# A change to a kernel

A Trainium2 kernel in raw Bass. Each change is traced through the code before it is run; then its result is given, and at the end why.

## The inputs

From the reference program:

~~~python
kernel_name = 'mk_seq_postln_d1_jaxref_r8_bbe017'
_drawn_inputs = setup_inputs
def setup_inputs(seed: int=0):
    np.random.seed(seed)
    _w = jnp.asarray
    def _L0_attn_setup():
        import jax, jax.numpy as jnp
        import numpy as np
        B, L, D_IN, D_OUT, H = (4, 256, 128, 128, 16)
        DH = D_OUT // H
        EPS = 1e-06
        def _rmsnorm(x, w):
            var = jnp.mean(jnp.square(x), axis=-1, keepdims=True)
            return x * jax.lax.rsqrt(var + EPS) * w
        key = jax.random.key(seed)
        ks = jax.random.split(key, 12)
        s_in = 1.0 / np.sqrt(D_IN)
        s_out = 1.0 / np.sqrt(D_OUT)
        return {'x': jax.random.normal(ks[0], (B, L, D_IN), jnp.float32), 'Wq': jax.random.normal(ks[1], (D_OUT, D_IN), jnp.float32) * s_in, 'Wk': jax.random.normal(ks[2], (D_OUT, D_IN), jnp.float32) * s_in, 'Wv': jax.random.normal(ks[3], (D_OUT, D_IN), jnp.float32) * s_in, 'Wg': jax.random.normal(ks[4], (D_OUT, D_IN), jnp.float32) * s_in, 'Wb': jax.random.normal(ks[5], (D_OUT, D_IN), jnp.float32) * s_in, 'Wa': jax.random.normal(ks[6], (H, D_IN), jnp.float32) * s_in, 'dt_bias': jnp.ones((H,), jnp.float32), 'A_log': jnp.log(jax.random.uniform(ks[7], (H,), jnp.float32, 0.001, 16.0)), 'norm_w': jnp.ones((DH,), jnp.float32), 'Wo': jax.random.normal(ks[8], (D_OUT, D_OUT), jnp.float32) * s_out, 'bo': jnp.zeros((D_OUT,), jnp.float32)}
    _L0_attn_in = _L0_attn_setup()
    def _L0_ffn_setup():
        import jax, jax.numpy as jnp
        import numpy as np
        S, B, H, I, E = (64, 2, 128, 352, 8)
        key = jax.random.key(seed)
        ks = jax.random.split(key, 5)
        return {'hidden_states': jax.random.normal(ks[0], (S, B, H), dtype=jnp.float32), 'router_w': jax.random.normal(ks[1], (E, H), dtype=jnp.float32) * 0.02, 'gate_w': jax.random.normal(ks[2], (E, I, H), dtype=jnp.float32) * 0.02, 'up_w': jax.random.normal(ks[3], (E, I, H), dtype=jnp.float32) * 0.02, 'down_w': jax.random.normal(ks[4], (E, H, I), dtype=jnp.float32) * 0.02}
    _L0_ffn_in = _L0_ffn_setup()
    _d = {'L0_attn_x': _L0_attn_in['x'], 'L0_attn_Wq': _L0_attn_in['Wq'], 'L0_attn_Wk': _L0_attn_in['Wk'], 'L0_attn_Wv': _L0_attn_in['Wv'], 'L0_attn_Wg': _L0_attn_in['Wg'], 'L0_attn_Wb': _L0_attn_in['Wb'], 'L0_attn_Wa': _L0_attn_in['Wa'], 'L0_attn_dt_bias': _L0_attn_in['dt_bias'], 'L0_attn_A_log': _L0_attn_in['A_log'], 'L0_attn_norm_w': _L0_attn_in['norm_w'], 'L0_attn_Wo': _L0_attn_in['Wo'], 'L0_attn_bo': _L0_attn_in['bo'], 'L0_ffn_router_w': _L0_ffn_in['router_w'], 'L0_ffn_gate_w': _L0_ffn_in['gate_w'], 'L0_ffn_up_w': _L0_ffn_in['up_w'], 'L0_ffn_down_w': _L0_ffn_in['down_w']}
    _x0 = _d['L0_attn_x']
    _d['L0_attn_x'] = jax.random.normal(jax.random.fold_in(jax.random.key(seed), 1), (16, 512, 128), dtype=_x0.dtype)
    del _x0
    return _d
def setup_inputs(seed=0):
    import zlib
    import numpy as np
    out = dict(_drawn_inputs(seed))
    spreads = {'L0_attn_dt_bias': (1.0, 0.6), 'L0_attn_norm_w': (1.0, 0.2), 'L0_attn_bo': (0.0, 0.1)}
    factors = {'L0_ffn_router_w': 6.232,
     'L0_ffn_gate_w': 5.903,
     'L0_ffn_up_w': 5.862,
     'L0_ffn_down_w': 5.863}
    for name, (base, spread) in spreads.items():
        noise = np.random.default_rng([zlib.crc32(name.encode()), seed]).standard_normal(out[name].shape)
        drawn = base * np.exp(spread * noise) if base else spread * noise
        out[name] = jnp.asarray(drawn.astype(out[name].dtype))
    for name, factor in factors.items():
        out[name] = (out[name] * factor).astype(out[name].dtype)
    return out
~~~

## The kernel

This version passes the check below. Parts that the changes do not touch are left out, as marked.

~~~python
from contextlib import ExitStack
import concourse.bass as bass
from concourse import mybir
F32 = mybir.dt.float32
I32 = mybir.dt.int32
ALU = mybir.AluOpType
ACT = mybir.ActivationFunctionType
AX = mybir.AxisListType.X
P = 128
NB, L, D = 16, 512, 128
H, DH = 16, 8
T, C = 32, 4
NW, NCH = L // T, T // C
# ... lines 14 to 16 left out
NT = NW * TW
E, I = 8, 352
# ... lines 19 to 21 left out
NF = NT + E - 1
# ... lines 23 to 31 left out
def block_kernel(nc, t):
    ctx = ExitStack()
    with ctx:
# ... lines 35 to 44 left out
        ident = sb("ident", [P, P])
# ... lines 46 to 51 left out
        neg_a = sb("neg_a", [P, 1])
# ... lines 53 to 59 left out
        logits = sb("logits", [P, NT, E])
# ... lines 61 to 83 left out
        def sa(name, shape):
            return att.enter_context(nc.sbuf_tensor(name, shape, F32))
        def two_a(name, shape):
            return [sa(f"{name}{n}", shape) for n in range(2)]
# ... lines 88 to 96 left out
        b_h = two_a("b_h", [P, DH * 2, C, NCH])
        kkqk = sa("kkqk", [P, DH, 320])
        u1, u2, u3 = (sa(f"u{n}", [P, DH * 2, C - n, NCH]) for n in (1, 2, 3))
        u_tmp = sa("u_tmp", [P, DH * 2, 2, NCH])
        v_h, k_gam, k_end, solve, q_gam = {}, {}, {}, {}, {}
        def of_block(n):
            k_gam[n] = sa(f"k_gam{n}", [P, NCH, 2, C, DH])
            k_end[n] = sa(f"k_end{n}", [P, NCH, 2, DH, C])
            solve[n] = sa(f"solve{n}", [P, NCH, DH * 2, C, C])
            q_gam[n] = sa(f"q_gam{n}", [P, NCH, DH, 2, C])
# ... lines 107 to 116 stand in the diff
        mix = sa("mix", [P, DH * 2, C, C])
        upd = sa("upd", [P, DH * 2 * DH, C + 1])
        x_res = sa("x_res", [P, WN])
        gate.update({n: sa(f"gate{n}", [P, WN]) for n in (0, 3, 4)})
        q_norm = [sa(f"q_norm{n}", [P, 2 * T]) for n in range(3)]
        qkd = two_a("qkd", [P, 160])
        s_keep = [sa(f"s_keep{n}", [P, DH, DH * 2]) for n in range(4)]
        d_keep = two_a("d_keep", [P, DH * 2, C, NCH])
        q_prod = two_a("q_prod", [P, DH, DH * 2, T // 2])
        y_prod = sa("y_prod", [P, 10 * DH * 2 * NCH])
# ... lines 127 to 133 left out
        psum = ctx.enter_context(nc.psum_tensor("banks", [P, 8, WN], F32))
        pb = [psum[:, n, :] for n in range(8)]
        chain_ps, y_ps, post_ps = pb[0:2], pb[2:4], pb[4]
        pre_ps = psum[:, 5:8, :]
        s_const, s_setup, s_neg_a = sem("s_const"), sem("s_setup"), sem("s_neg_a")
# ... lines 139 to 147 left out
        KEPT, EARLY = 21, 5
# ... lines 149 to 165 left out
        cand, before = (chain_ps[n][:, 2 * P:2 * P + TW * E].rearrange("p (t e) -> p t e", e=E) for n in range(2))
# ... lines 167 to 197 left out
        def table_a(eng, k):
            v = nc.vector
            shifted, whole, ends, past, coef_p = (tab[:, n, :] for n in range(5))
# ... lines 201 to 228 left out
        def first_part(eng):
            v, ends = nc.vector, tab[0:1, 2, :]
            eng.wait_ge(s_table_a, n_table_a)
            v.tensor_scalar(capped[:, 1:E + 1], ends, float(TA), None, ALU.min).then_inc(s_capped, 1)
# ... lines 233 to 332 left out
        def finish_sync(eng):
# ... lines 334 to 344 left out
            for n in range(NO):
                eng.wait_ge(s_scat[n], 16 * len(range(n, NF, NO)))
        def expert_turn(eng, tile):
            if tile < NF:
# ... lines 349 to 352 left out
                nc.tensor.transpose(turn_ps(tile)[:, 0:P], xs[tile % NR][:, 0:D], ident[:, :]).then_inc(s_xturn, 1)
# ... lines 354 to 384 left out
        def expert_turned(eng, tile):
            if tile < NF:
                after(eng, s_xturn, tile)
                after(eng, s_up, tile - NX)
                nc.scalar.activation(xs_t[tile % NX][:, :], turn_ps(tile)[:, 0:P], ACT.Copy).then_inc(s_xt, 1)
        def expert_square(eng, tile):
            if 0 <= tile < NF:
                after(eng, s_sum, tile)
                after(eng, s_var, tile - 2)
                nc.scalar.activation(res2_sq[tile % 2][:, :], res2[tile % NV][:, :], ACT.Square, scale=D ** -0.5,
                                     accum_out=var2[:, tile:tile + 1]).then_inc(s_var, 1)
        def expert_silu(eng, tile):
            if 0 <= tile < NF:
# ... lines 398 to 400 left out
        def expert_act(eng, step):
            expert_turned(eng, step + 3)
            expert_square(eng, step - 1)
# ... lines 404 to 410 stand in the diff
        def normed(step):
            if step < NORM:
                return 0
            if step <= last + 4:
                return min(step - 6, 2 * (step - NORM + 1))
            rooted = max([last] + [b for a, b in pairs + ends if b <= step - 2])
            return min(rooted, normed(step - 1) + 2)
# ... lines 418 to 437 left out
        def finish_act(eng):
            def norm(tile):
# ... lines 440 to 446 left out
                nc.scalar.activation(rows_out[tile % NO][:, :], res2[tile % NV][:, 0:D], ACT.Copy,
                                     scale=rstd2[:, tile:tile + 1]).then_inc(s_norm, 1)
            for step in range(ACT_TAIL, NF + 4):
                expert_act(eng, step)
                for tile in range(normed(step - 1), normed(step)):
                    norm(tile)
            assert normed(NF + 3) == NF
        def finish_pool(eng):
            past_end = eng.to_reg(NT * P - 1)
            def scatter(tile):
                after(eng, s_norm, tile)
                eng.indirect_dma_start(t["out"],
                                       bass.IndirectOffsetOnAxis(ap=xs[tile % NR][:, D:D + 1].bitcast(I32), axis=0),
                                       rows_out[tile % NO][:, :], None, bounds_check=past_end, oob_is_err=False) \
# ... lines 461 to 467 stand in the diff
                after(eng, s_var, b - 1)
                nc.gpsimd.tensor_tensor(rstd2[:, a:b], var2[:, a:b], minus_half[:, :].to_broadcast([P, b - a]), ALU.pow) \
                    .then_inc(s_rstd, 1)
            for tile in range(sent, NF):
                scatter(tile)
        def expert_sum(eng, tile):
            if 0 <= tile < NF:
                after(eng, s_down, tile)
                after(eng, s_norm, tile - NV)
                nc.vector.tensor_tensor(res2[tile % NV][:, 0:D], down_ps[tile % 2][:, 0:D], xs[tile % NR][:, 0:D], ALU.add) \
# ... lines 478 to 522 left out
        s_prod, s_read, s_mix, s_delta, s_upd, s_state = (
# ... lines 524 to 535 left out
            def step(self, label, win, ins):
                if self.dry:
                    self.steps.at[label, win] = len(self.steps.at) + 1
                else:
                    ins().then_inc(self.steps.sem, 1)
            def wait(self, steps, label, win):
                if not self.dry and (label, win) in steps.at:
                    self.eng.wait_ge(steps.sem, steps.at[label, win])
# ... lines 544 to 546 left out
            def wait_chunks(self, s, n):
                if not self.dry and n > 0:
                    self.eng.wait_ge(s, n)
        def pe_body(b):
            w, a, n, p, o = b.win, b.ahead, b.near, b.prv, b.old
            mm, tr = nc.tensor.matmul, nc.tensor.transpose
# ... lines 553 to 557 left out
            def project_heads(label, bank, win=a):
                out = bank[0:H, :].rearrange("p (b j c) -> p b c j", b=NB, j=C)
                x = x_ct[win % 2][:, :].rearrange("p (b c j) -> p b c j", b=NB, j=C)
                b.step(label, win, lambda: mm(out, w_a[:, :], x, start=True, stop=True))
            def k_norms(bank, win):
                b.step("nk", win, lambda: mm(bank, heads[:, :], k_sq[:, :], start=True, stop=True))
            def lag_sums(label, win, out, first, last):
                def go():
                    for d in range(DH):
                        i = mm(out[:, first:last], ident[:, :], kkqk[:, d, first:last], start=(d == 0), stop=(d == DH - 1))
                    if win == 0 and first:
                        for d in range(DH):
# ... lines 570 to 575 stand in the diff
                    b.eng.wait_ge(s_zero, 2)
                    for _ in range(3):
                        mm(chain_ps[1][:, 0:2 * P], no_token[:, 0:P], ctx_t[:, 0:2 * P], start=True, stop=True)
# ... lines 579 to 612 left out
            def y_chunks(win, m):
                out = y_slots(win)[:, :, 0:T // 2 - 1] if m == 0 else y_slots(win)[:, :, T // 2 - 1:T - 1]
                def go():
                    for d in range(DH):
                        i = mm(out, ident[:, :], q_prod[m][:, d, :, 1 - m:], start=(m == 0 and d == 0),
                               stop=(d == DH - 1), skip_group_check=True)
                    return i
                b.step(f"y{m}", win, go)
            def y_deltas():
                y = y_ps[p % 2].rearrange("p (n c j) -> p n j c", c=NCH, j=C)
                def go():
                    at = 0
                    for d in range(C - 1):
                        size = (C - 1 - d) * NCH
                        i = mm(y[:, :, d:C - 1, :], ident[:, :], y_prod[:, at:at + DH * 2 * size], start=False, stop=True,
                               skip_group_check=True)
                        at += DH * 2 * size
                    return i
                b.step("y", p, go)
            def residual(win):
                bank = post_ps
                def go():
                    mm(bank, ident[:, :], bias_o[:, :].unsqueeze(1).to_broadcast([P, TW, D]),
                       start=True, stop=False, skip_group_check=True)
                    for i in range(TW):
                        last = mm(bank[:, i * D:(i + 1) * D], x_res[:, i * P:(i + 1) * P], center[:, :],
                                  start=False, stop=False, skip_group_check=True)
                    return last
# ... lines 641 to 643 left out
                b.wait(act, "logits", win - 1)
                b.wait(dve, "ends", min(win - 1, NW - 5))
                b.step("res", win, go)
            def attention(win):
                bank = post_ps
                def go():
                    for i in range(TW):
                        last = mm(bank[:, i * D:(i + 1) * D], ctx_t[:, i * P:(i + 1) * P], w_o[:, :],
                                  start=False, stop=True, skip_group_check=True)
                    return last
                b.wait(pool, "ctx", win)
                b.step("attn", win, go)
            def turn(win):
                def go():
                    for i in range(TW):
                        last = tr(post_ps[:, i * P:(i + 1) * P], x1_all[:, win * TW + i, 0:D], ident[:, :])
                    return last
                b.wait(act, "x1_3", win)
                b.step("turn", win, go)
            def router(win):
                def go():
                    for i in range(TW):
                        last = mm(post_ps[:, i * E:(i + 1) * E], x1_ct[:, i, :], w_r[:, :], start=True, stop=True)
                    return last
                b.wait(act, "x1_ct", win)
                b.step("router", win, go)
            def count(r):
                out = count_of(r)
                def go():
                    hot = one_hot[:, :, :].rearrange("p t e -> p (t e)")
                    last = mm(out, below[:, :], hot, start=True, stop=False, skip_group_check=True)
                    for s in range(1, TW + 1):
                        last = mm(out[:, s * E:(TW + 1) * E], ones[:, :], hot[:, 0:(TW + 1 - s) * E],
                                  start=False, stop=(s == TW), skip_group_check=True)
                    return last
                b.wait(dve, "one_hot", r)
                b.step("count", r, go)
            def y_sums(win, out):
                def go():
                    for d in range(DH):
                        mm(out, ident[:, :], y_sq[:, d, :], start=(d == 0), stop=False)
                    return mm(out, ident[:, :], q_norm[win % 3][:, :], start=False, stop=True)
                b.wait(act, "y_sq", win)
                b.step("ms", win, go)
            def late_chunks(label, first, last):
                out = y_slots(w if b.last else p)[:, :, C * first - 1:C * last - 1]
                def go():
                    for d in range(DH):
                        i = mm(out, ident[:, :], q_prod[1][:, d, :, C * first - T // 2:C * last - T // 2], start=False,
                               stop=(d == DH - 1), skip_group_check=True)
                    return i
# ... lines 695 to 699 left out
            if b.last:
                residual(o)
                b.wait(pool, "q_prod7", p)
# ... lines 703 to 706 left out
                b.wait(dve, "qkd2", w)
# ... lines 708 to 732 left out
            if b.tail:
# ... lines 734 to 749 left out
                b.wait(dve, "ends", NW - 4)
# ... lines 751 to 773 left out
                b.wait(dve, "ends", NW - 3)
# ... lines 775 to 780 left out
                b.wait(dve, "ends", NW - 2)
                count(NW - 1)
                return
            if b.load:
# ... lines 785 to 790 left out
                if w:
                    b.wait(dve, "qkd2", a - 2)
# ... lines 793 to 795 left out
            if b.post:
                b.wait(pool, "q_prod7", p)
# ... lines 798 to 800 left out
            if b.load:
                if w == 0:
# ... lines 803 to 805 left out
                    lag_sums("kkqk", 0, pre_ps[:, 2, :], 96, 192)
                b.wait(act, "z_s", a)
                project("v", 2, zv_ps(a))
                b.wait(act, "tanh", a)
                project("k", 1, pre_ps[:, 0, :])
                project("q", 0, pre_ps[:, 1, :])
            if b.route:
                count(w - 3)
            if b.pre:
                b.wait(act, "v_s", a)
                b.wait(act, "q_sq", n)
                b.wait(pool, "qk2", n)
                b.wait(dve, "qkd2", n - 1)
                lag_sums("kkqk", n, pre_ps[:, 2, :], 0, 256)
            if b.load:
                b.wait(act, "kq_s", a)
                k_norms(pre_ps[:, 0, :], a)
            if b.post:
                b.wait(act, "kq_s", min(a, NW - 1))
                y_sums(p, pre_ps[:, 1, 0:2 * T])
# ... lines 826 to 831 left out
                b.wait(dve, "y_n7", w - 2)
                y_chunks(w, 0)
# ... lines 834 to 839 stand in the diff
            def keep(g):
                if g < 0 or g >= NW * NCH:
# ... lines 842 to 844 left out
                b.wait_chunks(s_upd, 2 * g + 2)
                b.wait(pool, f"q_prod{(g - 4) % NCH}", (g - 4) // NCH)
                b.step(f"s_keep{c}", win, lambda: A(s_keep[g % 4][:, :, :].rearrange("p d n -> p n d"),
                                                    bank[:, 0:P].rearrange("p (n d) -> p n d", d=DH), ACT.Copy))
# ... lines 849 to 865 left out
            def y_root():
                sums = pre_ps[:, 1 if p < NW - 2 else 2, 0:2 * T]
                b.wait(pe, "ms", p)
                b.wait(dve, "y_n7", p - 1)
                b.step("y_r0", p, lambda: A(y_rms[:, :], sums, ACT.Ln, scale=1.0 / DH))
                b.wait(act, "y_r0", p)
# ... lines 872 to 878 stand in the diff
                b.wait(act, "z_abs", win)
                b.step("z_exp", win, lambda: A(z_log[:, :], z_log[:, :], ACT.Exp, scale=-1.0))
# ... lines 881 to 894 stand in the diff
                b.step("q_sq", win, lambda: A(kkqk[:, :, 192:256] if win else y_sq[:, :, :],
                                              q_h[win % 2][:, :, :, :, :].rearrange("p d b j c -> p d (b j c)"), ACT.Square))
            def q_ends(win):
                b.wait(pool, "q_prod7", win - 2)
                b.step("q_raw", win, lambda: A(q_gam[win % 2][:, 1:NCH, :, :, 0].rearrange("p c d b -> p d b c"),
                                               q_h[win % 2][:, :, :, C - 1, 0:NCH - 1], ACT.Copy))
                to = q_gam[(win + 1) % 2][:, 0, :, :, 0] if win < NW - 1 else q_end[:, :, :]
                b.wait(pool, "q_prod0", win - 1)
                b.step("q_next", win, lambda: A(to, q_h[win % 2][:, :, :, C - 1, NCH - 1], ACT.Copy))
# ... lines 904 to 922 left out
            def x1(win):
# ... lines 924 to 928 left out
                for i in range(TW):
                    b.step(f"x1_{i}", win, lambda: A(x1_all[:, at + i, 0:D], post_ps[:, i * D:(i + 1) * D], ACT.Copy,
                                                     scale=rstd[:, i:i + 1]))
# ... lines 932 to 953 left out
            def start_up():
# ... lines 955 to 964 left out
                if not b.dry:
                    b.eng.wait_ge(s_head, 32)
                    A(neg_a[:, :], neg_a[:, :], ACT.Exp).then_inc(s_neg_a, 1)
# ... lines 968 to 981 left out
                if not b.dry:
                    nc.scalar.preload_act_table_set("natural_log_exp_and_others")
                    b.eng.wait_ge(s_setup, n_setup)
                    b.eng.wait_ge(s_neg_a, 1)
                    nc.scalar.mul(neg_a[:, :], neg_a[:, :], -1.0).then_inc(s_neg_a, 1)
# ... lines 987 to 1165 left out
        def pool_body(b):
            w, a, n, p, o = b.win, b.ahead, b.near, b.prv, b.old
            tt = nc.gpsimd.tensor_tensor
            def mul(label, win, out, x, y, op=ALU.mult):
                b.step(label, win, lambda: tt(out, x, y, op))
            def q_times_s(win, c):
# ... lines 1172 to 1181 left out
                s = s_keep[g % 4][:, :, :].rearrange("p d (e b) -> p d e b", b=2).unsqueeze(4).to_broadcast(shape)
                q = q_gam[win % 2][:, c, :, :, :].unsqueeze(2).to_broadcast(shape)
                at = c * C % (T // 2)
                mul(f"q_prod{c}", win, q_prod[c // 4][:, :, :, at:at + C].rearrange("p d (e b) j -> p d e b j", b=2), s, q)
            def context(o):
                b.wait_dma(s_yld, o + 1)
# ... lines 1188 to 1200 stand in the diff
                for d in range(C - 1):
                    size = (C - 1 - d) * NCH
                    mul(f"qk{d}", win, kkqk[:, :, at:at + 2 * size].rearrange("p d (b n) -> p d b n", b=2),
                        qh[:, :, :, d:C - 1, :].rearrange("p d b j c -> p d b (j c)"),
                        kh[:, :, :, 0:C - 1 - d, :].rearrange("p d b j c -> p d b (j c)"))
                    at += 2 * size
            def norm_root(win):
                b.wait(act, "ln_ln", win)
                mul("ln_r", win, rstd[:, :], rstd[:, :], minus_half[:, :].to_broadcast([P, TW]), ALU.pow)
# ... lines 1210 to 1213 left out
            def y_lags():
                b.wait(act, f"d_keep{NCH - 1}", p)
                b.wait(dve, "qkd2", p)
                b.wait(pe, "y", p - 1)
                at, from_q = 0, 0
                for d in range(C - 1):
                    size = (C - 1 - d) * NCH
                    shape = [P, DH, 2, size]
                    mul(f"y_prod{d}", p, y_prod[:, at:at + DH * 2 * size].rearrange("p (e b n) -> p e b n", e=DH, b=2),
                        d_keep[p % 2][:, :, 0:C - 1 - d, :].rearrange("p (e b) j c -> p e b (j c)", b=2),
                        qkd[p % 2][:, from_q:from_q + 2 * size].rearrange("p (b n) -> p b n", b=2).unsqueeze(1)
                        .to_broadcast(shape))
                    at, from_q = at + DH * 2 * size, from_q + 2 * size
            def sort(part, parts):
                first, last = SORTED[w], SORTED[w + 1]
                first, last = (first + (last - first) * k // parts for k in (part, part + 1))
                if first < last:
                    b.wait(dve, "place", (last - 1) // TW)
# ... lines 1232 to 1238 stand in the diff
                if not b.dry:
                    b.eng.wait_ge(s_setup, n_setup)
                b.wait(act, "alpha", 0)
                decay_powers(0)
# ... lines 1243 to 1250 stand in the diff
                mul("k_n", 1, kq_s[:, 0, :], kq_s[:, 0, :], k_sq[:, :])
                mul("k_end", 0, k_end[0][:, :, :, :, :].rearrange("p c b d j -> p b d j c"),
                    kh[:, :, :, :, :].rearrange("p d b j c -> p b d j c"), end)
                b.wait_dma(s_qld, 1)
                mul("q_gam", 0, q_gam[0][:, :, :, :, 1:C].rearrange("p c d b j -> p d b j c"), qh[:, :, :, 0:C - 1, :],
                    gam[:, :, :, 0:C - 1, :])
                query_key(0)
                b.wait(act, "z_ln", 1)
                mul("z_sum", 1, z_relu[:, :], z_relu[:, :], z_log[:, :], ALU.add)
# ... lines 1260 to 1292 left out
                sort_to((NW - 1) * TW, NW * TW)
                return
# ... lines 1295 to 1301 stand in the diff
                b.wait(pe, "kkqk" if n > 1 else "kk", n - 1)
                at = 0
                for d in range(1, C):
                    size = (C - d) * NCH
                    mul(f"kk{d}", n, kkqk[:, :, at:at + 2 * size].rearrange("p d (b n) -> p d b n", b=2),
                        kh[:, :, :, d:C, :].rearrange("p d b j c -> p d b (j c)"),
                        kh[:, :, :, 0:C - d, :].rearrange("p d b j c -> p d b (j c)"))
                    at += 2 * size
# ... lines 1310 to 1318 stand in the diff
                q_times_s(w, 1)
                sort(0, 4)
# ... lines 1321 to 1329 stand in the diff
                b.wait_chunks(s_upd, 2 * NCH * w)
                mul("k_end", n, k_end[n % 2][:, :, :, :, :].rearrange("p c b d j -> p b d j c"),
                    kh[:, :, :, :, :].rearrange("p d b j c -> p b d j c"), end)
                mul("q_gam", n, q_gam[n % 2][:, :, :, :, 1:C].rearrange("p c d b j -> p d b j c"), qh[:, :, :, 0:C - 1, :],
                    gam[:, :, :, 0:C - 1, :])
            if b.chain:
                q_times_s(w, 2)
                sort(1, 4)
                q_times_s(w, 3)
            if b.pre:
# ... lines 1340 to 1342 left out
                for d, u in ((1, u1), (2, u2), (3, u3)):
                    size = (C - d) * NCH
# ... lines 1345 to 1371 left out
            if b.pre:
# ... lines 1373 to 1375 left out
                mul("solve2", n, sv[:, :, 8:16:5, :], u2[:, :, :, :], bh[:, :, 0:2, :])
                b.wait(pool, "u3_b", n)
# ... lines 1378 to 1391 stand in the diff
            def y_n_part(i, parts=1):
                b.step(f"y_n{i + parts - 1}", p, lambda: v.tensor_tensor(
                    y_n[:, i:i + parts, :], y_ps[p % 2][:, i * 2 * T:(i + parts) * 2 * T].rearrange("p (e n) -> p e n", e=parts),
                    y_rms[:, :].unsqueeze(1).to_broadcast([P, parts, 2 * T]), ALU.mult))
            def kkd_part(d):
                at = lag_at[d]
                b.step(f"kkd{d}", n, lambda: v.tensor_tensor(lag(kkd, at, d), lag(ps, at, d), by[d - 1], ALU.mult))
            def q_lag(tile, at, d):
# ... lines 1400 to 1410 stand in the diff
                    q_norm[win % 3][:, :].rearrange("p (b c j) -> p b j c", b=2, j=C),
                    ps[:, 192:256].rearrange("p (b j c) -> p b j c", b=2, j=C), DH * DH * RMS_EPS, None, ALU.mult))
            def y_next_part():
                b.wait(pool, "q_prod0", w)
                b.wait(pe, "y", p)
                b.step("y_next", p, lambda: v.tensor_reduce(
                    y_ps[p % 2].rearrange("p (n t) -> p n t", t=T)[:, :, T - 1],
                    q_prod[0][:, :, :, 0].rearrange("p d n -> p n d"), AX, ALU.add))
            def route_part(r, k):
# ... lines 1420 to 1425 left out
                if k == 0:
                    b.wait(act, "logits", r)
# ... lines 1428 to 1441 left out
                if k == 5:
                    b.wait(pe, "count", r)
                    b.wait(dve, "ends", r - 1)
                    b.step("before", r, lambda: v.tensor_tensor(
                        before_r, count_of(r)[:, 0:TW * E].rearrange("p (t e) -> p t e", e=E),
                        over_e(end_of(r)[:, :]), ALU.add))
                if k == 6:
                    b.step("ends", r, lambda: v.tensor_tensor(end_of(r + 1)[:, :], count_of(r)[:, TW * E:(TW + 1) * E],
                                                              end_of(r)[:, :], ALU.add))
# ... lines 1451 to 1459 left out
            def start_up():
                kh, bh, sv = k_h[0], b_h[0], solve[0][:, :, :, :, :].rearrange("p c n i j -> p n (i j) c")
                def mul(label, out, x, y, op=ALU.mult):
                    b.step(label, 0, lambda: v.tensor_tensor(out, x, y, op))
# ... lines 1464 to 1477 left out
                for d in range(1, C):
                    size = (C - d) * NCH
# ... lines 1480 to 1482 left out
                    at += 2 * size
                b.wait(act, "alpha", 0)
                b.wait(pool, "gam3", 0)
# ... lines 1486 to 1488 left out
                u2_ps = y_ps[0][:, 0:256].rearrange("p (n j c) -> p n j c", j=2, c=NCH)
# ... lines 1490 to 1496 stand in the diff
                    b.wait(dve, f"kkd{d}", 0)
                    mul(label, u[:, :, :, :].rearrange("p (e b) j c -> p e b (j c)", b=2),
                        bh[:, :, d:C, :].rearrange("p (e b) j c -> p e b (j c)", b=2),
                        kkd_ps[:, lag_at[d]:lag_at[d] + 2 * size].rearrange("p (b n) -> p b n", b=2).unsqueeze(1)
                        .to_broadcast([P, DH, 2, size]))
# ... lines 1502 to 1523 left out
            def early(c):
                if b.post and c == (3 if b.last else 4):
# ... lines 1526 to 1531 stand in the diff
            def between(c, k):
# ... lines 1533 to 1604 left out
            def last_outputs():
# ... lines 1606 to 1609 left out
                ends = mix[:, :, :, :].rearrange("p n i j -> p n (i j)")[:, :, 0:DH]
# ... lines 1611 to 1619 left out
                for d in range(C - 1):
                    size = (C - 1 - d) * NCH
# ... lines 1622 to 1665 left out
            def chunk(c):
                live = b.chain and not b.dry
                e, g, par = b.eng, w * NCH + c, w % 2
# ... lines 1669 to 1674 left out
                if live:
# ... lines 1676 to 1679 left out
                    v.tensor_tensor(pr[:, :, 0:DH].rearrange("p (e b j) d -> p e b j d", e=DH, b=2),
                                    s_in.unsqueeze(3).to_broadcast(wide),
                                    k_gam[par][:, c, :, :, :].unsqueeze(1).to_broadcast(wide), ALU.mult).then_inc(s_prod, 1)
# ... lines 1683 to 1686 left out
                    if c % 2 == 0:
                        b.wait(act, f"fill{c // 2}", w)
# ... lines 1689 to 1695 stand in the diff
                    v.tensor_reduce(k_s, pr, AX, ALU.add).then_inc(s_read, 1)
                between(c, 0)
                if live:
                    e.wait_ge(s_read, g + 1)
                    v.tensor_tensor(mix[:, :, :, :], solve[par][:, c, :, :, :],
                                    k_s.rearrange("p (n j) -> p n j", j=C).unsqueeze(2).to_broadcast([P, DH * 2, C, C]),
                                    ALU.mult).then_inc(s_mix, 1)
                between(c, 1)
                if live:
                    e.wait_ge(s_mix, g + 1)
                    v.tensor_reduce(delta, mix[:, :, :, :], AX, ALU.add).then_inc(s_delta, 1)
                between(c, 2)
                if live:
                    e.wait_ge(s_delta, g + 1)
                    v.tensor_tensor(upd[:, :, 0:C].rearrange("p (e b d) j -> p e b d j", e=DH, b=2),
# ... lines 1711 to 1713 left out
                                    ALU.mult).then_inc(s_upd, 1)
                between(c, 3)
                if live:
# ... lines 1717 to 1720 left out
                    e.wait_ge(s_upd, 2 * g + 2)
                    v.tensor_reduce(after[:, 0:P], upd[:, :, :], AX, ALU.add).then_inc(s_state, 1)
# ... lines 1723 to 1730 left out
        def sp_body(b):
# ... lines 1732 to 1741 left out
            def z_store(win, by):
                b.wait(by, "z_s", win)
# ... lines 1744 to 1746 left out
            def z_load(win):
                b.wait(act, "z_ln", win - 1)
# ... lines 1749 to 1759 left out
            def v_store(win, by):
                b.wait(by, "v_s", win)
# ... lines 1762 to 1777 left out
            def k_store(win, by):
                b.wait(by, "k_n", win)
                b.wait_dma(s_kld, win - 1)
                e.dma_start(spread(k_dram[win % 2]), kq_s[:, 0, :].rearrange("p (b n) -> p b n", b=NB // 2)).then_inc(s_kst, 16)
            def k_load(win):
                b.wait(pool, "q_gam", win - 2)
                b.wait_dma(s_kst, win + 1)
                e.dma_start(k_h[win % 2][:, :, :, :, :].rearrange("p d b j c -> p (d b j c)"), packed(k_dram[win % 2])).then_inc(s_kld, 16)
            if b.start:
# ... lines 1787 to 1810 left out
                if not b.dry:
                    e.wait_ge(s_setup, n_setup)
                    e.dma_start(t["x_sorted"][E * REGION:E * (REGION + P), :].rearrange("(m p) d -> p m d", p=P),
                                no_token[:, :].unsqueeze(1).to_broadcast([P, E, D + 1])).then_inc(s_pad, 16)
# ... lines 1815 to 1906 left out
        def load(e, s, *names):
            for name in names:
                e.dma_start(tiles[name], t["consts"][name]).then_inc(s, 16)
        def fold_weights(e):
            e.wait_ge(s_const, n_const)
            nc.vector.tensor_copy(x1_all[:, :, D].bitcast(I32), token).then_inc(s_setup, 1)
            nc.vector.tensor_copy(no_token[:, D:D + 1].bitcast(I32), none_f[:, :]).then_inc(s_setup, 1)
            e.wait_ge(s_zero, 2)
            e.wait_ge(s_setup, n_setup)
            nc.vector.tensor_scalar(w_o[:, :], w_o[:, :], norm_w[:, 0:1], None, ALU.mult).then_inc(s_fold, 1)
            nc.vector.tensor_reduce(mean_b[:, :], bias_o[:, :], AX, ALU.add).then_inc(s_fold, 1)
            e.wait_ge(s_fold, 2)
            nc.vector.tensor_reduce(mean_w[:, :], w_o[:, :], AX, ALU.add).then_inc(s_fold, 1)
# ... lines 1920 to 1929 left out
            nc.vector.tensor_scalar(tile_no[:, :], none_f[:, :], -float(NT * P), None, ALU.add).then_inc(s_fold, 1)
            e.wait_ge(s_fold, n_fold)
        def late_constants(e):
            load(e, s_const, "below", "w_r")
            e.dma_start(bias_o[:, :], t["bo"].rearrange("(o n) -> o n", o=1).to_broadcast([P, D])).then_inc(s_const, 16)
            e.dma_start(iota_t[:, :], t["iota_t"]).then_inc(s_iota, 16)
        @block.sync
        def _(eng):
            def setup(e):
# ... lines 1939 to 1941 left out
                for tile, src in ((dt_h, t["dt_bias"]), (neg_a, t["A_log"])):
                    e.dma_start(tile[:, :], src.rearrange("(h o) -> h o", o=1).unsqueeze(0)
                                .to_broadcast([NB // 2, H, 1])).then_inc(s_head, 16)
                load(e, s_const, "w_o", "iota_e", "none")
                e.dma_start(norm_w[:, :], t["norm_w"].rearrange("(d o) -> d o", o=1).unsqueeze(0)
                            .to_broadcast([H, DH, 1])).then_inc(s_const, 16)
# ... lines 1948 to 1963 left out
        def _(eng):
            def setup(e):
                for n in range(2):
                    nc.gpsimd.memset(solve[n][:, :, :, :, :], 0.0).then_inc(s_setup, 1)
# ... lines 1968 to 1970 left out
        def _(eng):
            def setup(e):
                nc.vector.memset(no_token[:, 0:D], 0.0).then_inc(s_zero, 1)
# ... lines 1974 to 1980 stand in the diff
                nc.vector.memset(done_a[:, E:E + 1], 0.0).then_inc(s_setup, 1)
                nc.vector.memset(ln_eps[:, :], LN_EPS).then_inc(s_setup, 1)
                nc.vector.memset(q_gam[0][:, 0, :, :, 0], 0.0).then_inc(s_setup, 1)
# ... lines 1984 to 2028 left out
~~~

## The check

Each version is built for the chip and then run in the instruction-level simulator with its race detector on. The run must end, and the outputs must be finite and agree with the reference within bounds. A version can fail by a data race, a semaphore race, a deadlock, NaN or inf, wrong values, a read of memory that it has not written, or a refusal by the build. The simulator fills memory that was never written with NaN and refuses most reads of bytes that still belong to an earlier tile.

## Change 1, to the kernel above

~~~diff
--- before.py
+++ after.py
@@ -107,10 +107,10 @@
         of_block(0)
         v_h[1], v_h[2] = (sa(f"v_h{n}", [P, DH * 2 * C, NCH]) for n in (1, 2))
         v_h[0] = sa("v_h0", [P, DH * 2 * C, NCH])
-        a_h = two_a("a_h", [P, 2, C, NCH])
+        a_h = sa("a_h", [P, 2, C, NCH])
         z_h = sa("z_h", [P, 2 * T])
         z_relu, z_log = sa("z_relu", [P, 2 * T]), sa("z_log", [P, 2 * T])
-        decays = two_a("decays", [P, 2, 9, NCH])
+        decays = two_a("decays", [P, 2, 12, NCH])
         of_block(1)
         kkd = sa("kkd", [P, 96])
         prod = sa("prod", [P, 4, DH * 2 * C, DH + 1])
@@ -404,7 +404,7 @@
             expert_silu(eng, step + 2)
         mid = list(range(KEPT - 4, NF - 18, 3))
         last = mid[-1]
-        ends = [(0, KEPT - 4), (NF - 2, NF - 1), (NF - 1, NF)]
+        ends = [(0, KEPT - 4), (NF - 2, NF)]
         mids = list(zip(mid, mid[1:]))
         pairs = [(last, last + 3)] + [(a, a + 2) for a in range(last + 3, NF - 2, 2)]
         n_newton, NORM = 11, KEPT - 3
@@ -461,7 +461,7 @@
                     .then_inc(s_scat[tile % NO], 16)
             sent = 0
             for n, (a, b) in enumerate(ends):
-                until = normed(min(b, NF - 1) - 1) if n else 0
+                until = a if n else 0
                 for tile in range(sent, until):
                     scatter(tile)
                 sent = max(sent, until)
@@ -570,6 +570,21 @@
                             i = mm(out[:, last:last + 64], ident[:, :], y_sq[:, d, :], start=(d == 0), stop=(d == DH - 1))
                     return i
                 b.step(label, win, go)
+            def log_sums(win):
+                out = post_ps[:, 64:64 + 2 * 11 * NCH].rearrange("p (b k c) -> p b k c", b=2, c=NCH)
+                def go():
+                    i = None
+                    for z in (z_relu, z_log):
+                        z = z[:, :].rearrange("p (b j c) -> p b j c", b=2, j=C)
+                        for k, j, size in ((3, 0, 4), (4, 1, 5), (5, 2, 5), (6, 3, 1), (8, 3, 3)):
+                            mm(out[:, :, k:k + size, :], ident[:, :], z[:, :, j:j + 1, :].to_broadcast([P, 2, size, NCH]),
+                               start=(i is None), stop=False, skip_group_check=True)
+                            i = k
+                        i = mm(out[:, :, 0:3, :], ident[:, :], z[:, :, 1:C, :], start=False, stop=True, skip_group_check=True)
+                    return i
+                b.wait(act, "z_ln", win)
+                b.wait(act, "logits", win - 5)
+                b.step("log_sums", win, go)
             def start_up():
                 k_at, q_at, z_at, v_at, b_at, g_at = pb[5], pb[6], pb[7], post_ps, y_ps[0], y_ps[1]
                 if not b.dry:
@@ -834,6 +849,8 @@
             if b.out:
                 turn(o)
                 router(o)
+            if b.load:
+                log_sums(a)
         def act_body(b):
             w, a, n, p, o = b.win, b.ahead, b.near, b.prv, b.old
             A = nc.scalar.activation
@@ -872,7 +889,8 @@
                 b.step("y_r1", p, lambda: A(y_rms[:, :], y_rms[:, :], ACT.Exp, scale=-0.5))
             def softplus(win):
                 b.wait_dma(s_zld, win + 1)
-                b.wait(act, "alpha", win - 1)
+                b.wait(act, "alpha", win - 1 if win < 2 else None)
+                b.wait(pe, "log_sums", win - 1)
                 b.step("z_relu", win, lambda: A(z_relu[:, :], z_h[:, :], ACT.Relu, bias=dt_h[:, 0:1]))
                 b.wait(pool, "z_sum", win - 1)
                 b.step("z_abs", win, lambda: A(z_log[:, :], z_h[:, :], ACT.Abs, bias=dt_h[:, 0:1]))
@@ -881,14 +899,24 @@
                 b.wait(act, "z_exp", win)
                 b.step("z_ln", win, lambda: A(z_log[:, :], z_log[:, :], ACT.Ln, bias=1.0))
             def decay_of(win):
-                al = a_h[win % 2][:, :, :, :]
+                if win > 1:
+                    b.wait(pe, "log_sums", win)
+                    b.wait(dve, "qkd2", win - 2)
+                    b.wait(pool, "q_gam", win - 2)
+                    b.wait_chunks(s_upd, 2 * NCH * (win - 1))
+                    b.step("alpha", win, lambda: A(decays[win % 2][:, :, 0:11, :].rearrange("p b k c -> p b (k c)"),
+                                                   post_ps[:, 64:64 + 2 * 11 * NCH].rearrange("p (b n) -> p b n", b=2), ACT.Exp,
+                                                   scale=neg_a[:, 0:1]))
+                    return
+                al = a_h[:, :, :, :]
                 b.wait(pool, "z_sum", win)
-                b.wait(dve, "qkd2", win - 2)
-                b.wait(pool, "gam3", win - 2)
+                b.wait(dve, "kkd1", win - 1)
+                b.wait(pool, "gam3", win - 1)
                 b.step("alpha", win, lambda: A(al.rearrange("p b j c -> p (b j c)"), z_relu[:, :], ACT.Exp, scale=neg_a[:, 0:1]))
                 b.wait_chunks(s_upd, 2 * NCH * (win - 1))
                 b.wait(act, "alpha", win)
-                b.step("decay_ends", win, lambda: A(decays[win % 2][:, :, 0:8:7, :], al[:, :, 0:4:3, :], ACT.Copy))
+                b.step("decay_ends", win, lambda: A(decays[win % 2][:, :, 3:11:7, :], al[:, :, 0:4:3, :], ACT.Copy))
+                b.step("decay_ones", win, lambda: A(decays[win % 2][:, :, 0:3, :], al[:, :, 1:4, :], ACT.Copy))
             def q_squares(win):
                 b.wait_dma(s_qld, win + 1)
                 b.wait(pe, "kkqk", win - 1 if win > 1 else None)
@@ -1188,13 +1216,13 @@
                 b.wait(pe, "attn", o - 1)
                 mul("ctx", o, ctx_t[:, :], y_ch[:, :], gate[o % 5][:, :])
             def decay_powers(win):
-                al, dk = a_h[win % 2], decays[win % 2]
-                mul("decay1", win, dk[:, :, 4:7:2, :], al[:, :, 2:4, :], al[:, :, 1:3, :])
-                mul("gam1", win, dk[:, :, 1, :], al[:, :, 1, :], al[:, :, 0, :])
+                al, dk = a_h, decays[win % 2]
+                mul("decay1", win, dk[:, :, 7:10:2, :], al[:, :, 2:4, :], al[:, :, 1:3, :])
+                mul("gam1", win, dk[:, :, 4, :], al[:, :, 1, :], al[:, :, 0, :])
                 b.wait(pool, "decay1", win)
-                mul("decay2", win, dk[:, :, 2:6:3, :], dk[:, :, 4:7:2, :], al[:, :, 0:2, :])
+                mul("decay2", win, dk[:, :, 5:9:3, :], dk[:, :, 7:10:2, :], al[:, :, 0:2, :])
                 b.wait(pool, "gam1", win)
-                mul("gam3", win, dk[:, :, 3, :], dk[:, :, 6, :], dk[:, :, 1, :])
+                mul("gam3", win, dk[:, :, 6, :], dk[:, :, 9, :], dk[:, :, 4, :])
             def query_key(win):
                 kh, qh, at = k_h[win % 2], q_h[win % 2], 96
                 b.wait(pe, "kkqk", win - 1)
@@ -1232,7 +1260,7 @@
                     if not b.dry:
                         to_sorted(b.eng, first, last)
             def start_up():
-                al, dk = a_h[0], decays[0]
+                dk = decays[0]
                 kh, qh = k_h[0], q_h[0]
                 b.wait(act, "z_ln", 0)
                 mul("z_sum", 0, z_relu[:, :], z_relu[:, :], z_log[:, :], ALU.add)
@@ -1243,8 +1271,8 @@
                 b.wait_dma(s_kld, 1)
                 b.wait(act, "decay_ends", 0)
                 b.wait(pool, "gam3", 0)
-                gam = dk[:, :, 0:4, :].unsqueeze(1).to_broadcast([P, DH, 2, C, NCH])
-                end = dk[:, :, 5:9, :].unsqueeze(2).to_broadcast([P, 2, DH, C, NCH])
+                gam = dk[:, :, 3:7, :].unsqueeze(1).to_broadcast([P, DH, 2, C, NCH])
+                end = dk[:, :, 8:12, :].unsqueeze(2).to_broadcast([P, 2, DH, C, NCH])
                 mul("k_gam", 0, k_gam[0][:, :, :, :, :].rearrange("p c b j d -> p d b j c"), kh[:, :, :, :, :], gam)
                 b.wait(act, "k_r", 1)
                 b.wait(act, "kq_s", 1)
@@ -1295,7 +1323,7 @@
             if b.post:
                 q_times_s(p, NCH - 1)
                 y_lags()
-            al, dk = a_h[n % 2], decays[n % 2]
+            dk = decays[n % 2]
             kh, qh = k_h[n % 2], q_h[n % 2]
             if b.pre:
                 b.wait_dma(s_kld, n + 1)
@@ -1310,9 +1338,10 @@
             if b.chain:
                 q_times_s(w, 0)
             if b.pre:
-                b.wait(act, "alpha", n)
-                b.wait_chunks(s_upd, 2 * NCH * w)
-                decay_powers(n)
+                if n < 2:
+                    b.wait(act, "alpha", n)
+                    b.wait_chunks(s_upd, 2 * NCH * w)
+                    decay_powers(n)
                 b.wait_dma(s_qld, n + 1)
                 query_key(n)
             if b.chain:
@@ -1321,9 +1350,9 @@
             if b.out:
                 context(o)
             if b.pre:
-                gam = dk[:, :, 0:4, :].unsqueeze(1).to_broadcast([P, DH, 2, C, NCH])
-                end = dk[:, :, 5:9, :].unsqueeze(2).to_broadcast([P, 2, DH, C, NCH])
-                b.wait(act, "decay_ends", n)
+                gam = dk[:, :, 3:7, :].unsqueeze(1).to_broadcast([P, DH, 2, C, NCH])
+                end = dk[:, :, 8:12, :].unsqueeze(2).to_broadcast([P, 2, DH, C, NCH])
+                b.wait(act, "decay_ends" if n < 2 else "alpha", n)
                 b.wait(pool, "gam3", n)
                 b.wait_chunks(s_prod, NCH * w)
                 mul("k_gam", n, k_gam[n % 2][:, :, :, :, :].rearrange("p c b j d -> p d b j c"), kh[:, :, :, :, :], gam)
@@ -1378,14 +1407,11 @@
                 mul("solve3", n, sv[:, :, 12, :], u3[:, :, 0, :], bh[:, :, 0, :])
             if b.chain:
                 q_times_s(w, 6)
-            if b.load:
-                b.wait(act, "z_ln", a)
-                mul("z_sum", a, z_relu[:, :], z_relu[:, :], z_log[:, :], ALU.add)
         def dve_body(b):
             w, a, n, p, o = b.win, b.ahead, b.near, b.prv, b.old
             v = nc.vector
-            ps, al, dk, qd = pre_ps[:, 2, :], a_h[n % 2], decays[n % 2], qkd[n % 2]
-            by = (al[:, :, 1:4, :], dk[:, :, 4:7:2, :], dk[:, :, 5:6, :])
+            ps, dk, qd = pre_ps[:, 2, :], decays[n % 2], qkd[n % 2]
+            by = (dk[:, :, 0:3, :], dk[:, :, 7:10:2, :], dk[:, :, 8:9, :])
             lag_at = (None, 0, 48, 80)
             def lag(tile, at, d):
                 return tile[:, at:at + 2 * (C - d) * NCH].rearrange("p (b j c) -> p b j c", b=2, c=NCH)
@@ -1400,11 +1426,11 @@
                 return tile[:, at:at + 2 * (C - 1 - d) * NCH].rearrange("p (b j c) -> p b j c", b=2, c=NCH)
             def qkd_part(d, win=n):
                 to, at = qkd[win % 2], (0, 48, 80)[d]
-                al_w, dk_w = a_h[win % 2], decays[win % 2]
+                dk_w = decays[win % 2]
                 if d == 0:
                     b.step("qkd0", win, lambda: v.tensor_copy(to[:, 0:48], ps[:, 96:144]))
                 else:
-                    over = al_w[:, :, 1:C - 1, :] if d == 1 else dk_w[:, :, 4:5, :]
+                    over = dk_w[:, :, 0:2, :] if d == 1 else dk_w[:, :, 7:8, :]
                     b.step(f"qkd{d}", win, lambda: v.tensor_tensor(q_lag(to, at, d), q_lag(ps, 96 + at, d), over, ALU.mult))
             def q_norm_part(win=n):
                 b.step("q_norm", win, lambda: v.tensor_scalar(
@@ -1490,7 +1516,7 @@
                 u3_ps = y_ps[0][:, 256:384].rearrange("p (n j c) -> p n j c", j=1, c=NCH)
                 for d in range(1, C):
                     mul(f"kkd{d}", lag(kkd_ps, lag_at[d], d), lag(chain_ps[0][:, 256:352], lag_at[d], d),
-                        (a_h[0][:, :, 1:4, :], decays[0][:, :, 4:7:2, :], decays[0][:, :, 5:6, :])[d - 1])
+                        (a_h[:, :, 1:4, :], decays[0][:, :, 7:10:2, :], decays[0][:, :, 8:9, :])[d - 1])
                 b.wait_dma(s_bld, 1)
                 for label, d, u in (("u1", 1, u1_ps), ("u1_s", 1, u1), ("u2", 2, u2_ps), ("u3", 3, u3_ps)):
                     size = (C - d) * NCH
@@ -1526,6 +1552,7 @@
                     b.wait_dma(s_yst, p)
                 if b.pre and c == 4:
                     b.wait(pool, "gam3", n)
+                    b.wait(act, "decay_ones" if n < 2 else "alpha", n)
                     b.wait(pool if n > 1 else dve, "u3", n - 1)
                     b.wait(pool, "y_prod2", n - 2)
                     b.wait(pe, "ms", n - 3)
@@ -1689,7 +1716,7 @@
                 early(c)
                 if live:
                     v.tensor_tensor(upd[:, :, C].rearrange("p (e b d) -> p e b d", e=DH, b=2), s_in,
-                                    decays[par][:, :, 3, c].unsqueeze(1).unsqueeze(3).to_broadcast([P, DH, 2, DH]),
+                                    decays[par][:, :, 6, c].unsqueeze(1).unsqueeze(3).to_broadcast([P, DH, 2, DH]),
                                     ALU.mult).then_inc(s_upd, 1)
                 if live:
                     e.wait_ge(s_prod, g + 1)
@@ -1974,7 +2001,7 @@
                 nc.vector.memset(ctx_t[:, 0:2 * P], 0.0).then_inc(s_zero, 1)
                 nc.vector.memset(chain_ps[0][:, 0:P], 0.0).then_inc(s_setup, 1)
                 for n in range(2):
-                    nc.vector.memset(decays[n][:, :, 8, :], 1.0).then_inc(s_setup, 1)
+                    nc.vector.memset(decays[n][:, :, 11, :], 1.0).then_inc(s_setup, 1)
                 nc.vector.memset(one_hot[:, TW, :], 0.0).then_inc(s_setup, 1)
                 nc.vector.memset(minus_half[:, :], -0.5).then_inc(s_setup, 1)
                 nc.vector.memset(capped[:, 0:1], 0.0).then_inc(s_setup, 1)
~~~

### Trace

1. The hunks in order.
- `a_h` becomes one buffer; `decays` goes from 9 to 12 rows.
- `ends` merges its last two ranges, and `until = a`.
- PE gains `log_sums`, writing `post_ps` columns 64 to 239, called last in the body under `b.load`.
- ACT: `softplus` waits for `log_sums(win-1)`. `decay_of` reads `post_ps` for win > 1, and windows 0 and 1 gain `decay_ones`.
- Pool: the powers move up three rows and run only for windows 0 and 1; the loop's `z_sum` is removed.
- DVE: the factors `by`, `over` and the `upd` decay take new rows, and `early` at c == 4 waits for `decay_ones` or `alpha`. The memset of ones moves to row 11.

2. Row arithmetic. T=32, C=4, NCH=8, so the output is 2·11·8 = 176 columns, 64 to 239. The (k, j, size) list gives row 3 = z0; row 4 = z0+z1; row 5 = z0+z1+z2; row 6 = z0 to z3; row 7 = z1+z2; row 8 = z1+z2+z3; row 9 = z2+z3; row 10 = z3. The final matmul gives rows 0 to 2 = z1, z2, z3. After Exp these equal the old products shifted by three, with 1.0 in row 11, which `decays[win % 2][:, :, 0:11, :]` never touches. `3:7`, `8:12`, `7:10:2` and `8:9` all fit. The values agree.

3. Accumulation. Only the first matmul has `start=True`, since `i = k` is then 3. It clears the bits of the bank. The next matmul adds on rows 4 to 6 and overwrites rows 7 and 8, whose bits are clear; later matmuls follow the same rule. The second z adds everywhere, because all eleven rows are then set. Moving operands reach 2·5·8 = 80 columns, fp32 from SBUF, with three free dims. Legal.

4. Does z survive until it is read? `z_relu(win)` follows `b.wait(pe, "log_sums", win - 1)`. For win = 2 there is no `log_sums(1)`, and the `alpha` wait is dropped by `None`. `decay_of(1)` itself contains `b.wait(act, "alpha", win)` ahead of `decay_ends`, on the ACT queue. The old `softplus(2)` waited for `alpha(1)`, so that call stands earlier. That wait orders the overwrite of `z_relu`. `z_abs(2)` still waits for `z_sum(1)` from Pool's start-up.

5. Single `a_h`: window 1 writes after `kkd1(0)`, the last reader of window 0 on DVE, and after `gam3(0)` on Pool, which stands behind Pool's last reader, `decay2`. `qkd1` now reads `decays` instead, so no later `a_h` reader exists in window 0. For window 0, `qkd1` needs `decay_ones(0)`; its start-up neighbours are left out. The printed path is PE `kkqk` behind Pool's `qk` steps, behind `kq_s` 1. It is not decisive here.

6. Reuse of `decays` for win > 1: `alpha` waits for `qkd2(win-2)`, `q_gam(win-2)` and `s_upd` at 16·(win-1). For win = 2 that is 16, both updates of all eight chunks of window 0. DVE's new wait in `early` covers the next reads, and Pool waits for `alpha` before `k_gam`. Closed.

7. `ends`: NT = 16·4 = 64, NF = 71, `mid` = 17, 20, …, 50, so `last` = 50. `pairs` are (50,53), then (53,55) to (67,69), and the last range is (69,71). `normed(72)` = 69 and `normed(73)` = min(71, 71) = 71, so the assert holds. Scatters 0 to 68 need norms below 69, which do not depend on that root. No cycle is visible.

8. Space: `a_h` saves 256 bytes per partition and `decays` adds 384, a growth of 128. The total cannot be formed.

9. Which windows share `post_ps` when `log_sums` runs? Pool's start-up makes `z_sum(1)` and the old loop began with `z_sum(a)`, so a = 2 at w = 0, giving a = w+2. The route call is `count(w - 3)`, which waits for `one_hot(w-3)` and hence for its logits. It stands before `router(o)` in the body, so router w-3 must belong to an earlier step. With p = w-1, this gives o = w-2 = a-4.

10. A middle trip, w = 6: o = 4, a = 8. PE issues `turn(4)`, then `router(4)` into columns 0 to 31 of bank 4, then `log_sums(8)`. Its waits are `z_ln(8)` and `b.wait(act, "logits", win - 5)`, that is logits(3). `residual(4)` had already waited for logits(3), so this wait adds nothing. Does anything hold `log_sums(8)` behind logits(4)? `z_ln(8)` could only if logits(4) preceded it in ACT's order; that order is left out. `z_ln(a)` feeds the early z path, while logits(4) cannot start until `router(4)`, the PE instruction just ahead.

11. What do the two touch? ACT's logits step evacuates the router result from `post_ps`, columns 0 to 31, all 128 partitions. `log_sums` writes columns 64 to 239 of the same 2 KiB bank on the same quadrants. Disjoint columns do not help: the Trainium skill's PSUM page says a TensorE write and a ScalarE read collide by bank × 32-partition quadrant, and the chip does not arbitrate. ACT needs `router(4)` only, so both can be in flight. The first such trip is w = 2 (o = 0, a = 4), where the logits index is -1 and no wait is emitted. The last is w = 13 (o = 11, a = 15), which waits for logits(10).

12. Is the reverse side ordered? `alpha(a)` waits for `log_sums(a)` and then reads bank 4. The next step's `count` stands behind `z_s` of a later window, so ACT order may cover it; ACT's call order is left out. Whether `alpha(a)` stands ahead of `x1_ct(o)`, which would close a cycle through `router(o)`, is likewise not printed.

13. Weighing: arithmetic, buffer reuse and the tail hold on the printed lines. The exposed place is `log_sums(a)` beside the logits read of window a-4, with its wait one window short. A bank conflict in PSUM is the likely first failure. The doubt is ACT's unseen order, and whether disjoint columns are reported.

Verdict before the run: it fails with a data race (chance of passing: 40 in 100).

### Result

The version failed with a data race.

~~~text
PsumBankConflict: PSUM bank conflict (core 0): Activation READ(banks) and the earlier PE WRITE(banks) both use PSUM bank 4, partitions 0-31, and nothing orders them: the earlier instruction is PE instruction #203 and engine Activation is only synchronized with PE instructions through #191.
Prior Instruction I-3017 :  PE Matmult out=[dt.float32@banks_set+2112:[[4096, 128], [88, 2], [1, 24]]] in=[dt.float32@z_log_set+8:[[64, 128], [32, 2], [1, 24]], dt.float32@ident_set:[[128, 128], [1, 128]]] start_tensor_calc=False stop_tensor_calc=True tile_size=(128, 128) tile_position=(0, 0)  update:S[s_pe]++1
Current Instruction I-8004 : ACT Activation wait:S[s_pe]>=55 out=[dt.float32@logits_set:[[512, 128], [1, 32]]] in=[dt.float32@banks_set+2048:[[4096, 128], [1, 32]], 0, 1, 0] func=ActivationFunctionType.Copy  update:S[s_act]++1
~~~

## Trying a fix

Steps 10 and 11 found it: `router(o)` is likely PE #191, the 12 matmuls of `log_sums(a)` end at #203, and Activation's logits read knows PE only through #191. `log_sums` must wait for the logits of `o`, the router result just ahead.

~~~diff
--- before.py
+++ after.py
@@ -584,5 +584,5 @@
                     return i
                 b.wait(act, "z_ln", win)
-                b.wait(act, "logits", win - 5)
+                b.wait(act, "logits", o)
                 b.step("log_sums", win, go)
             def start_up():
~~~

With `o` the wait names the router just issued, so every write of `log_sums` follows the logits read. A cycle is unlikely: Activation reached that read knowing PE only through #191, so it needed nothing of `log_sums` first. No space or count changes. The remaining risk is the reverse side, `alpha` reading bank 4 against the next window's `residual`, whose order rests on left-out lines. Chance of passing: 86 in 100.

The patched version failed with a data race.

~~~text
RaceCondition: Single-core race (core 0)
WRITE(q_gam1) without proper synchronization with prior op READ(q_gam1) which is Pool instruction #525, but this WRITE is only synchronized with Pool instructions through #524.
Prior Instruction I-11697 :  PL TensorTensor wait:S[s_act]>=747 out=[dt.float32@q_prod1_set+8:[[2048, 128], [16, 128], [1, 4]]] in=[dt.float32@s_keep2_set:[[128, 128], [1, 128], [0, 4]], dt.float32@q_gam1_set+384:[[512, 128], [8, 8], [0, 8], [1, 8]]] op=AluOpType.mult  update:S[s_pool]++1
Current Instruction I-11736 :  PL TensorTensor out=[dt.float32@q_gam1_set+1:[[512, 128], [4, 16], [1, 3], [64, 8]]] in=[dt.float32@q_h1_set:[[512, 128], [32, 16], [1, 24]], dt.float32@decays1_set+24:[[192, 128], [0, 8], [96, 2], [1, 24]]] op=AluOpType.mult  update:S[s_pool]++1
~~~

### A second try, on top of the first

The first fault is gone; another that it hid now shows. Pool's `q_gam` write into `q_gam1` follows Pool #525, which reads offset 384 = 6·64, so chunk 6: `q_times_s` of window n-2. Pool is synchronized only through #524, likely `solve3`, just ahead. Before the change, `decay_powers(n)` stood after `q_prod7` of window p = n-2, and waiting for its `gam3` covered both last reads. The guard `if n < 2` removed those steps, so for later n `wait` finds no `gam3` entry and emits nothing. Earlier windows were likely covered through the load path. A repair needs a Pool wait for `q_prod7` of n-2, the last reader; it covers chunk 6 too. `k_gam` and `k_end` keep their own `s_prod` and `s_upd` waits.

~~~diff
--- before.py
+++ after.py
@@ -1354,4 +1354,5 @@
                 end = dk[:, :, 8:12, :].unsqueeze(2).to_broadcast([P, 2, DH, C, NCH])
                 b.wait(act, "decay_ends" if n < 2 else "alpha", n)
+                b.wait(pool, "q_prod7", n - 2)
                 b.wait(pool, "gam3", n)
                 b.wait_chunks(s_prod, NCH * w)
~~~

`q_prod7` of window p is issued at the head of the same Pool step, after #525, so its count covers both reads before `q_gam` writes. The wait names an earlier Pool instruction and cannot close a cycle; for n = 1 no entry exists and nothing is emitted. No buffer grows. The remaining risk is an order that `gam3` or `z_sum` once gave in left-out lines, or the merged tail range, neither yet reached by the run. Chance of passing: 80 in 100.

The patched version passed the check.

The passing run confirms both waits in the simulator, not on a chip. The first keeps `log_sums` off bank 4 until the logits read is done; the second makes Pool finish `q_prod7` before `q_gam`. The second message reports a missing order between two Pool instructions on the same 128 partitions; it does not show that a chip would have overwritten data still being read. The change stays whole. The load path remains a guess at left-out lines. The order of `alpha`'s bank 4 read before later PE writes passed, but still rests on left-out lines.

## Why change 1 failed

The PSUM page of the Trainium skill decides the first fault: engines conflict by bank and quadrant, not by column. Before the change no `log_sums` followed the router. On a chip, overlap raises `PSUM_COLLISION`, and reads that collide mostly return wrong data. For the second, a wait on a removed step emits nothing, so order it carried for other buffers goes too; `gam3` had carried it for `q_gam`.

The trace in hindsight. Steps 9 to 11 decided the first fault and hold. The first run settles step 13's doubt whether disjoint columns are reported, and step 10's open ACT order: nothing there held `log_sums` behind the logits read. Step 13's statement that buffer reuse holds is false for `q_gam`: step 6 followed only `decays`, and no step asked what else the wait for `gam3` had ordered once `decay_powers` stopped at window 1. The possible cycle of step 12 did not appear, and its reverse side passed in the patched version without a further wait, so left-out lines order it. The tail of step 7 passed as well.

To carry over. When a PE step is added in spare columns of a PSUM bank already in use, compare the window index of each wait with the window whose result another engine is still reading from that bank, since within one bank and quadrant disjoint columns give no protection. When a step is removed, list what else the waits on it had ordered.
